# A change to a kernel

A Trainium2 kernel in Tile for eight cores. Each change is traced through the code before it is run; then its result is given, and at the end why.

## The inputs

From the reference program:

~~~python
kernel_name = 'mk_cond_seq_d2_seqx_r4_787b85'
~~~

The reference program's inputs, by name, type and shape, before any split over the cores:

~~~text
x: bfloat16 [2, 1024, 288]
cond_1152: bfloat16 [2, 288]
L0_cond_W_qkv: bfloat16 [288, 864]
L0_cond_b_qkv: bfloat16 [864]
L0_cond_W_proj: bfloat16 [288, 288]
L0_cond_b_proj: bfloat16 [288]
L0_cond_W_fc1: bfloat16 [288, 1152]
L0_cond_b_fc1: bfloat16 [1152]
L0_cond_W_fc2: bfloat16 [1152, 288]
L0_cond_b_fc2: bfloat16 [288]
L0_cond_W_ada: bfloat16 [288, 1728]
L0_cond_b_ada: bfloat16 [1728]
L1_cond_w_adaln: bfloat16 [288, 1728]
L1_cond_b_adaln: bfloat16 [1728]
L1_cond_w_qkv: bfloat16 [288, 864]
L1_cond_b_qkv: bfloat16 [864]
L1_cond_w_proj: bfloat16 [288, 288]
L1_cond_b_proj: bfloat16 [288]
L1_cond_w_gate: bfloat16 [288, 4]
L1_cond_w1: bfloat16 [4, 288, 1152]
L1_cond_b1: bfloat16 [4, 1152]
L1_cond_w2: bfloat16 [4, 1152, 288]
L1_cond_b2: bfloat16 [4, 288]
~~~

## The kernel

This version passes the check below.

~~~python
import concourse.bass as bass
import concourse.tile as tile
from concourse import mybir
from concourse.libnrt import PhysicalAddress, logical_to_physical_core_id
from concourse.masks import make_identity
F32 = mybir.dt.float32
F16 = mybir.dt.float16
BF16 = mybir.dt.bfloat16
ACTF = mybir.ActivationFunctionType
OP = mybir.AluOpType
AX = mybir.AxisListType
PSUM = bass.MemoryType.PSUM
SHIFT = 30.0
DEN_MIN, DEN_MAX = 1e-28, 1e30
QS = 18 ** -0.5
KV_V = 512
KV_W = 512 + 304
GELU = ACTF.Gelu_apprx_tanh
GELU_C = 0.7978845608028654
def input_shard_spec():
    return {"x": ("core_a", ("core_b", "hbm"), None), "cond_1152": ("core_a", None)}
def chip_peers(arm):
    node = arm.node_id_4
    base = arm.logical % 128 - arm.logical % 8
    addr = [PhysicalAddress.from_phys(logical_to_physical_core_id(base + r, node, trn_type="TRN2"))
            for r in range(8)]
    return arm.logical % 8, addr
def kk(k):
    return 97 if k == 2 else 96
def kernel(tc, ins, outs):
    nc = tc.nc
    with tc.tile_pool(name="w", bufs=1) as W, tc.tile_pool(name="act", bufs=1) as A, \
            tc.tile_pool(name="tmp", bufs=3) as T, \
            tc.tile_pool(name="ps_s", bufs=2, space=PSUM) as PS, \
            tc.tile_pool(name="ps_o", bufs=1, space=PSUM) as PO, \
            tc.tile_pool(name="ps_m", bufs=2, space=PSUM) as PM:
        with tc.manual_schedule(engines={mybir.EngineType.PE, mybir.EngineType.Activation, mybir.EngineType.DVE,
                                        mybir.EngineType.Pool}):
            Kernel(tc, nc, ins, outs[0], W, A, T, PS, PO, PM).run()
class Kernel:
    def __init__(self, tc, nc, ins, out, W, A, T, PS, PO, PM):
        self.tc, self.nc, self.ins, self.out = tc, nc, ins, out
        self.W, self.A, self.T, self.PS, self.PO, self.PM = W, A, T, PS, PO, PM
        self.gate_dep = None
        self.last_gelu = None
    def mps(self, dt=F32, n=512):
        return self.PM.tile([128, n], dt, name="ps_m", tag="m")
    def order(self, later, earlier, sync=False):
        self.tc.add_manual_dep(
            later.ins, earlier.ins.name,
            mybir.DependencyInfo(mybir.DependencyClass.Sync if sync else mybir.DependencyClass.NoSync,
                                 mybir.DependencyReason.DATA), reason="order")
    def dma(self, eng, out, in_):
        d = eng.dma_start(out=out, in_=in_)
        if self.gate_dep is not None:
            self.order(d, self.gate_dep, sync=True)
        return d
    def load_aug(self, eng, name, w, b, n, tag=None):
        t = self.W.tile([97, 3, n], BF16, name=name, tag=tag or name)
        self.dma(eng, t[0:96, :, :], w.rearrange("(k p) n -> p k n", p=96))
        self.dma(eng, t[96:97, 2, :], b)
        return t
    def load_qkv(self, l, w, b, engs):
        wr = w.rearrange("(k p) n -> p k n", p=96)
        with self.nc.allow_non_contiguous_dma(reason="16 short runs per bias row"):
            for i in range(2):
                self.dma(engs[1], self.wqk[l][96:97, 2, i, :, :].rearrange("p q (h d) -> p (q h) d", d=32)[:, :, 0:18],
                         b[None, 288 * i:288 * (i + 1)].rearrange("o (h d) -> o h d", d=18))
        self.dma(engs[0], self.qkv_w[l][0:96, :, 0:576], wr[:, :, 0:576])
        self.dma(engs[0], self.qkv_w[l][0:96, :, 576:864], wr[:, :, 576:864])
        self.dma(engs[1], self.qkv_w[l][96:97, 2, 576:864], b[None, 576:864])
    def clear_qk(self, l, eng):
        w = self.wqk[l]
        eng.memset(w[96:97, 2], 0.0)
        for i, v in enumerate((-SHIFT / QS, 1.0)):
            eng.memset(w[96:97, 2, i, :, :].rearrange("p q (h d) -> p (q h) d", d=32)[:, :, 18:19], v)
        eng.memset(w[0:96], 0.0)
    def pad_qk(self, l, engs, parts=(0, 1)):
        w, src = self.wqk[l], self.qkv_w[l]
        for n, (i, q) in enumerate((i, q) for i in parts for q in range(4)):
            engs[n % len(engs)].tensor_copy(
                w[0:96, :, i, q, :].rearrange("p k (h d) -> p k h d", d=32)[:, :, :, 0:18],
                src[0:96, :, i * 288 + q * 72:i * 288 + (q + 1) * 72].rearrange("p k (h d) -> p k h d", d=18))
    def act_set_exp(self):
        p = self.nc.scalar.preload_act_table_set("exp_and_others")
        if self.last_gelu is not None:
            self.order(p, self.last_gelu)
    def ln_stats(self, src):
        nc, T = self.nc, self.T
        st = T.tile([128, 6], F32, name="st", tag="st")
        mv = T.tile([128, 2], F32, name="mv", tag="mv")
        rs = T.tile([128, 1], F32, name="rs", tag="rs")
        nc.vector.bn_stats(st[:], src)
        nc.vector.bn_aggr(mv[:], st[:])
        nc.vector.tensor_scalar(rs[:], mv[:, 1:2], 1e-6, None, OP.add)
        nc.gpsimd.tensor_tensor(rs[:], rs[:], self.mhalf[:], OP.pow)
        return mv, rs
    def ln_stats2(self, x):
        nc, T = self.nc, self.T
        st = T.tile([128, 2, 6], F32, name="st2", tag="st2", bufs=1)
        mv = T.tile([128, 2, 2], F32, name="mv2", tag="mv2", bufs=1)
        rs = T.tile([128, 2], F32, name="rs2", tag="rs2", bufs=1)
        for t in range(2):
            nc.vector.bn_stats(st[:, t, :], x[:, t, :])
        for t in range(2):
            nc.vector.bn_aggr(mv[:, t, :], st[:, t, :])
        nc.vector.tensor_scalar(rs[:], mv[:, :, 1], 1e-6, None, OP.add)
        nc.gpsimd.tensor_tensor(rs[:], rs[:], self.mhalf[:].to_broadcast([128, 2]), OP.pow)
        return [(mv[:, t, :], rs[:, t:t + 1]) for t in range(2)]
    def ln_apply(self, src, xh, mr):
        return self.nc.vector.tensor_scalar(xh, src, mr[0][:, 0:1], mr[1][:], OP.subtract, OP.mult)
    def transposes(self, xh):
        ps = self.PM.tile([96, 3, 128], F16, name="ps_t", tag="m")
        for c in range(3):
            self.nc.tensor.transpose(ps[:, c, :], xh[:, c * 96:(c + 1) * 96], self.ident[:])
        return ps
    def modulate(self, ps, hT, ss, o, act_help):
        nc = self.nc
        for c in range(3):
            if act_help:
                nc.scalar.activation(hT[0:96, c, :], ps[:, c, :], ACTF.Identity,
                                     bias=ss[:, o + c:o + c + 1], scale=ss[:, o + 3 + c:o + 4 + c])
            else:
                nc.vector.tensor_scalar(hT[0:96, c, :], ps[:, c, :],
                                        ss[:, o + 3 + c:o + 4 + c], ss[:, o + c:o + c + 1], OP.mult, OP.add)
    def warm(self, n, pool=None, tag=None):
        ps = pool.tile([128, 512], F32, name="warm", tag=tag) if pool else self.mps()
        for _ in range(n):
            self.nc.tensor.matmul(ps[:], lhsT=self.zero[:, 0:128], rhs=self.zero[:], start=True, stop=True)
    def new_hT(self, name):
        t = self.A.tile([97, 3, 128], F16, name=name)
        self.nc.gpsimd.memset(t[96:97, 2, :], 1.0)
        return t
    def ada_cols(self, l, o, first=False):
        nc = self.nc
        w = self.ada_w[l]
        ss = self.ss[l]
        ps = self.PS.tile([128, 1024], F32, name="s_ps", tag="s") if first else self.mps()
        for jj in range(2):
            j = jj + o // 2
            for c in range(3):
                for k in range(3):
                    nc.tensor.matmul(ps[0:96, jj * 3 + c:jj * 3 + c + 1],
                                     lhsT=w[0:kk(k), k, j * 288 + c * 96:j * 288 + c * 96 + 96],
                                     rhs=self.sc[0:kk(k), k:k + 1], start=(k == 0), stop=(k == 2))
        nc.vector.tensor_copy(ss[:, o:o + 3], ps[0:96, 0:3])
        nc.vector.tensor_scalar(ss[:, o + 3:o + 6], ps[0:96, 3:6], 1.0, None, OP.add)
    def ada_gate(self, l, j, dt=F32):
        nc = self.nc
        ps = self.mps()
        for k in range(3):
            nc.tensor.matmul(ps[:, 0:288], lhsT=self.scb[0:kk(k), k, :],
                             rhs=self.ada_w[l][0:kk(k), k, j * 288:(j + 1) * 288], start=(k == 0), stop=(k == 2))
        gt = self.W.tile([128, 288], dt, name="g%d_%d" % (l, j), tag="g%d%d" % (l, j))
        nc.vector.tensor_copy(gt[:], ps[:, 0:288])
        return gt
    def k_proj(self, l, t, hT, engs, pool=None, tag=None):
        nc = self.nc
        for p, e in enumerate(engs):
            n = 4 // len(engs)
            ps = pool.tile([128, 512], F32, name="k_ps", tag=tag) if pool else self.mps()
            for i in range(n):
                for k in range(3):
                    nc.tensor.matmul(ps[:, i * 128:(i + 1) * 128], lhsT=self.wqk[l][0:kk(k), k, 1, n * p + i, :],
                                     rhs=hT[0:kk(k), k, :], start=(k == 0 and i == 0), stop=(k == 2),
                                     skip_group_check=True)
            dst = self.kv[l][t][0][:, p * n * 128:(p + 1) * n * 128]
            if e is nc.scalar:
                nc.scalar.copy(dst, ps[:, 0:128 * n])
            else:
                nc.vector.tensor_copy(dst, ps[:, 0:128 * n])
    def v_proj(self, l, t, hT):
        nc = self.nc
        ps = self.mps()
        for k in range(3):
            nc.tensor.matmul(ps[:, 0:288], lhsT=hT[0:kk(k), k, :], rhs=self.qkv_w[l][0:kk(k), k, 576:864],
                             start=(k == 0), stop=(k == 2))
        nc.vector.tensor_copy(self.kv[l][t][0][:, KV_V:].rearrange("p (h d) -> p h d", d=19)[:, :, 0:18],
                              ps[:, 0:288].rearrange("p (h d) -> p h d", d=18))
    def q_proj(self, l, t, hT, act, wide=False):
        nc = self.nc
        for p in range(2):
            ps = self.PS.tile([128, 1024], F32, name="q_ps", tag="s") if wide else self.mps()
            for i in range(2):
                for k in range(3):
                    nc.tensor.matmul(ps[:, i * 128:(i + 1) * 128], lhsT=self.wqk[l][0:kk(k), k, 0, 2 * p + i, :],
                                     rhs=hT[0:kk(k), k, :], start=(k == 0 and i == 0), stop=(k == 2),
                                     skip_group_check=True)
            for j in range(4):
                r = slice(32 * j, 32 * j + 32)
                dst, src = self.qm[t][r, j, 2 * p:2 * p + 2, :], ps[r, 0:256].rearrange("p (q n) -> p q n", n=128)
                if p in act:
                    nc.scalar.copy(dst, src)
                else:
                    nc.vector.tensor_copy(dst, src)
    def exchange(self, l, ts):
        tc = self.tc
        recv = [self.kv[l][t][j] for j in range(1, 4) for t in ts]
        with tc.collective(replica_groups=[list(range(8))], shared_outs=[t[:] for t in recv], sems=4) as cc:
            passed = cc.remote_sem_update_broadcast(cc.sems[3]).ins
            for arm in tc.SwitchCoreId([mybir.EngineType.Pool], n=512):
                r, addr = chip_peers(arm)
                for j in range(1, 4):
                    pa = addr[r - r % 4 + (r - j) % 4]
                    for t in ts:
                        cc.remote_dma(self.kv[l][t][j][:], self.kv[l][t][0][:], remote_sem=cc.sems[j - 1],
                                      pid=pa.pnc, routing_id=pa.rid, dma_engine_mask=0xffff)
            for j in range(1, 4):
                cc.wait_inc(cc.sems[j - 1], 16 * len(ts), acquire=[self.kv[l][t][j][:] for t in ts])
            cc.wait_inc(cc.sems[3], passed.remote_sem_inc(), acquire=[self.kv[l][ts[-1]][3][:]])
    def S(self, u):
        nc = self.nc
        l, qt, halves = self.units[u]
        sp = self.PS.tile([128, 2, 512], F32, name="s_ps", tag="s")
        for i, (q, (j, kt)) in enumerate(halves):
            nc.tensor.matmul(sp[:, i, :], lhsT=self.kv[l][kt][j][:, q * 128:(q + 1) * 128],
                             rhs=self.qm[qt][:, :, q, :], start=True, stop=True)
        pt = self.T.tile([128, 2, 512], BF16, name="pt", tag="pt", bufs=3)
        nc.scalar.activation(pt[:], sp[:], ACTF.Exp, scale=QS)
        self.pts[u] = pt
    def PV(self, u):
        nc = self.nc
        l, qt, halves = self.units[u]
        pt = self.pts.pop(u)
        n = self.seen.get((l, qt), 0)
        if n == 0:
            self.o_ps[l, qt] = self.PO.tile([128, 512], F32, name="o_ps%d" % qt, tag="o%d" % qt)
        o = self.o_ps[l, qt]
        last = None
        for i, (q, (j, kt)) in enumerate(halves):
            for jh in range(4):
                h = 4 * q + jh
                last = nc.tensor.matmul(
                    o[:, h * 19:(h + 1) * 19], lhsT=pt[:, i, jh * 128:(jh + 1) * 128],
                    rhs=self.kv[l][kt][j][:, KV_V + h * 19:KV_V + (h + 1) * 19],
                    start=(n == 0 and jh == 0 and i == 0), stop=(n == 15), skip_group_check=True)
        self.seen[l, qt] = n + 1
        return last
    def range_check(self, l, t):
        nc, T = self.nc, self.T
        den = self.o_ps[l, t][:, 0:304].rearrange("p (h d) -> p h d", d=19)[:, :, 18]
        low = T.tile([128, 16], F32, name="low", tag="low", bufs=2)
        good = T.tile([128, 16], F32, name="good", tag="good", bufs=2)
        cnt = T.tile([128, 1], F16, name="cntg", tag="cntg", bufs=2)
        nc.vector.tensor_scalar(low[:], den, DEN_MIN, None, OP.is_ge)
        nc.vector.scalar_tensor_tensor(good[:], den, DEN_MAX, low[:], OP.is_le, OP.mult)
        with nc.allow_low_precision(reason="a count of at most 16 is exact in fp16"):
            nc.vector.tensor_reduce(cnt[:], good[:], AX.X, OP.add)
        return cnt
    def range_flag(self, cnt):
        nc = self.nc
        ps = self.mps()
        nc.tensor.matmul(ps[:, 0:1], lhsT=self.ones[:], rhs=cnt[:], start=True, stop=True)
        flag = self.T.tile([1, 1], mybir.dt.int32, name="flag", tag="flag", bufs=2)
        nc.vector.tensor_scalar(flag[:], ps[0:1, 0:1], 2047.5, None, OP.is_lt)
        return flag
    def true_max_attention(self, l, t):
        tc, nc, T = self.tc, self.nc, self.T
        o = self.o_ps[l, t]
        sp = self.PS.tile([128, 8, 128], F32, name="s_ps", tag="s")
        pT = self.PM.tile([128, 1024], BF16, name="ps_t", tag="m")
        buf = T.tile([128, 36 * 128], BF16, name="hmall", tag="hmall", bufs=2)
        mx = T.tile([128, 2], F32, name="mx", tag="mx", bufs=1)
        pf, pf2 = buf[:, 0:1024], buf[:, 1024:2048]
        qmf = self.qm[t][:].rearrange("p j q n -> p (j q n)")
        pe, dve, act = self.sems[l, t]
        with tc.tile_critical(name="true_max_%d_%d" % (l, t), sync_engine=mybir.EngineType.PE, no_gpsimd_drain=True):
            E = mybir.EngineType
            engs = [E.PE, E.DVE, E.Activation]
            nc.tensor.matmul(o[:, 0:304], lhsT=self.zero[:, 0:128], rhs=self.zero[:, 0:304],
                             start=True, stop=True, skip_group_check=True)
            with nc.Fori(0, 4, engines=engs) as q, nc.Fori(0, 4, engines=engs) as jh:
                n = q * 4 + jh
                nc.tensor.wait_ge(act, n)
                for i in range(8):
                    mm = nc.tensor.matmul(sp[:, i, :], lhsT=qmf[:, bass.ds((jh * 4 + q) * 128, 128)],
                                          rhs=self.kv[l][i % 2][i // 2][:, bass.ds(q * 128, 128)],
                                          start=(i % 4 == 0), stop=True, skip_group_check=True)
                mm.then_inc(pe, 1)
                nc.vector.wait_ge(pe, n * 3 + 1)
                nc.vector.tensor_reduce(mx[:, 0:1], sp[:], AX.XY, OP.max).then_inc(dve, 1)
                nc.vector.wait_ge(dve, n * 3 + 1)
                nc.vector.tensor_scalar(mx[:, 1:2], mx[:, 0:1], -QS, None, OP.mult).then_inc(dve, 1)
                nc.scalar.wait_ge(dve, n * 3 + 2)
                nc.scalar.activation(pf, sp[:].rearrange("p i n -> p (i n)"), ACTF.Exp, bias=mx[:, 1:2],
                                     scale=QS).then_inc(act, 1)
                nc.tensor.wait_ge(act, n + 1)
                for i in range(8):
                    mm = nc.tensor.transpose(pT[:, i * 128:(i + 1) * 128], pf[:, i * 128:(i + 1) * 128],
                                             self.ident_b[:])
                mm.then_inc(pe, 1)
                nc.vector.wait_ge(pe, n * 3 + 2)
                nc.vector.tensor_copy(pf2, pT[:]).then_inc(dve, 1)
                nc.tensor.wait_ge(dve, n * 3 + 3)
                for i in range(8):
                    mm = nc.tensor.matmul(o[:, bass.ds(n * 19, 19)], lhsT=pf2[:, i * 128:(i + 1) * 128],
                                          rhs=self.kv[l][i % 2][i // 2][:, bass.ds(n * 19 + KV_V, 19)],
                                          start=False, stop=(i == 7), skip_group_check=True)
                mm.then_inc(pe, 1)
    def attn_out(self, l, t, xres, xo, wp):
        nc = self.nc
        osb = self.T.tile([128, 288], F16, name="osb", tag="osb", bufs=2)
        rec = self.T.tile([128, 16], F32, name="rec", tag="rec")
        oT = self.oT[l][t]
        def normalize():
            ov = self.o_ps[l, t][:, 0:304].rearrange("p (h d) -> p h d", d=19)
            nc.vector.reciprocal(rec[:], ov[:, :, 18])
            nc.vector.tensor_tensor(osb[:].rearrange("p (h d) -> p h d", d=18), ov[:, :, 0:18],
                                    rec[:, :, None].to_broadcast([128, 16, 18]), OP.mult)
        def o_transpose():
            ps = self.PM.tile([72, 4, 128], F16, name="ps_t", tag="m")
            for c in range(4):
                nc.tensor.transpose(ps[:, c, :], osb[:, c * 72:(c + 1) * 72], self.ident[:])
            nc.vector.tensor_copy(oT[0:72, :, :], ps[:])
        def project():
            ps = self.mps()
            for c in range(4):
                n = 73 if c == 3 else 72
                nc.tensor.matmul(ps[:, 0:288], lhsT=oT[0:n, c, :], rhs=wp()[0:n, c, :], start=(c == 0), stop=(c == 3))
            nc.vector.tensor_tensor(xo[:], ps[:, 0:288], xres, OP.add)
        normalize()
        cnt = self.range_check(l, t)
        yield "norm", 1
        o_transpose()
        flag = self.range_flag(cnt)
        yield "oT", 1
        project()
        E = mybir.EngineType
        bad = nc.values_load(flag[:], engines=[E.PE, E.Activation, E.DVE])
        with self.tc.If(bad > 0):
            self.true_max_attention(l, t)
            normalize()
            o_transpose()
            project()
    def norm_T(self, src, hT, ss, o, gap, label, act_help=False, gap0=0):
        xh = self.T.tile([128, 288], F16, name="xh", tag="xh", bufs=2)
        mr = self.ln_stats(src)
        yield label, gap0
        self.ln_apply(src, xh[:], mr)
        yield label + "A", gap
        self.modulate(self.transposes(xh[:]), hT, ss, o, act_help)
        yield label + "T", 1
    def fc1_group(self, ps, w1, chunks, hT):
        nc = self.nc
        for i, c in enumerate(chunks):
            for k in range(3):
                nc.tensor.matmul(ps[:, i * 128:(i + 1) * 128], lhsT=w1[0:kk(k), k, c * 128:(c + 1) * 128],
                                 rhs=hT[0:kk(k), k, :], start=(k == 0 and i % 4 == 0), stop=(k == 2),
                                 skip_group_check=True)
    def fc2(self, w2, b2, hm, ps):
        nc = self.nc
        nc.tensor.matmul(ps[:, 0:288], lhsT=self.ones[:], rhs=b2[:], start=True, stop=False)
        for c in range(9):
            nc.tensor.matmul(ps[:, 0:288], lhsT=hm[:, c, :], rhs=w2[:, c, :], start=False, stop=(c == 8))
    def chain0(self, t):
        nc, A, T = self.nc, self.A, self.T
        x2 = A.tile([128, 288], F32, name="x2_%d" % t)
        yield from self.attn_out(0, t, self.xt[:, t, :], x2, lambda: self.G["wp0"])
        h2T = self.new_hT("h2T0_%d" % t)
        yield from self.norm_T(x2[:], h2T, self.ss[0], 6, 1, "proj")
        full = T.tile([128, 36, 128], F16, name="hmall", tag="hmall", bufs=2)
        hm = full[:, 0:9, :]
        if t == 0:
            v = full[:, 9:27, :].rearrange("p c n -> p (c n)").bitcast(F32).rearrange("p (c n) -> p c n", n=128)
            th = full[:, 27:36, :]
            for g in range(3):
                r = slice(3 * g, 3 * g + 3)
                ps = self.mps()
                self.fc1_group(ps, self.fc1, range(3 * g, 3 * g + 3), h2T)
                nc.vector.tensor_scalar(hm[:, r, :], ps[:, 0:384].rearrange("p (c n) -> p c n", n=128), 0.5, None,
                                        OP.mult)
                nc.vector.scalar_tensor_tensor(v[:, r, :], hm[:, r, :], 4 * 0.044715, hm[:, r, :], OP.mult, OP.mult)
                nc.vector.scalar_tensor_tensor(v[:, r, :], v[:, r, :], 1.0, hm[:, r, :], OP.add, OP.mult)
                yield "fc1%d" % g, 1
            for g in range(3):
                r = slice(3 * g, 3 * g + 3)
                nc.scalar.activation(th[:, r, :], v[:, r, :], ACTF.Tanh, scale=2 * GELU_C)
                yield "tanh%d" % g, 1
                nc.vector.scalar_tensor_tensor(hm[:, r, :], th[:, r, :], 1.0, hm[:, r, :], OP.add, OP.mult)
        else:
            for g in range(3):
                ps = self.mps()
                self.fc1_group(ps, self.fc1, range(3 * g, 3 * g + 3), h2T)
                self.last_gelu = nc.scalar.activation(hm[:, 3 * g:3 * g + 3, :],
                                                      ps[:, 0:384].rearrange("p (c n) -> p c n", n=128), GELU)
            self.act_set_exp()
        yield "gelu", 1
        ps = self.mps()
        self.fc2(self.w2g, self.b2g, hm, ps)
        x3 = A.tile([128, 288], F32, name="x3_%d" % t)
        nc.vector.tensor_tensor(x3[:], ps[:, 0:288], x2[:], OP.add)
        self.x3[t] = x3
        hT = self.new_hT("hT1_%d" % t)
        yield from self.norm_T(x3[:], hT, self.ss[1], 0, 1, "fc2")
        self.k_proj(1, t, hT, [nc.vector, nc.scalar])
        yield "k", 1
        self.v_proj(1, t, hT)
        self.exchange(1, [t])
        yield "v", 1
        self.q_proj(1, t, hT, (1,) if t else (0, 1))
        yield "q", 1
    def gating(self, hT):
        nc, T = self.nc, self.T
        lg = T.tile([128, 4], F32, name="lg", tag="lg")
        ps = self.mps()
        for k in range(3):
            nc.tensor.matmul(ps[:, 0:4], lhsT=hT[0:96, k, :], rhs=self.L1["gate"][:, k, :],
                             start=(k == 0), stop=(k == 2))
        nc.vector.tensor_copy(lg[:], ps[:, 0:4])
        cnt = T.tile([128, 4], F32, name="cnt", tag="cnt")
        cmp = T.tile([128, 4, 4], F32, name="cmp", tag="cmp")
        for j in range(4):
            lj = lg[:, j:j + 1]
            if j > 0:
                nc.vector.tensor_tensor(cmp[:, j, 0:j], lj.to_broadcast([128, j]), lg[:, 0:j], OP.is_gt)
            nc.vector.tensor_tensor(cmp[:, j, j:4], lj.to_broadcast([128, 4 - j]), lg[:, j:4], OP.is_ge)
        nc.vector.tensor_reduce(cnt[:], cmp[:].rearrange("p j e -> p e j"), AX.X, OP.add)
        sel = T.tile([128, 4], F32, name="sel", tag="sel")
        nc.vector.tensor_scalar(sel[:], cnt[:], 2.5, None, OP.is_lt)
        sl = T.tile([128, 4], F32, name="sl", tag="sl")
        nc.vector.tensor_tensor(sl[:], sel[:], lg[:], OP.mult)
        sm = T.tile([128, 1], F32, name="sm", tag="sm")
        nc.vector.tensor_reduce(sm[:], sl[:], AX.X, OP.add)
        d = T.tile([128, 4], F32, name="d", tag="d")
        nc.vector.tensor_scalar(d[:], lg[:], 2.0, sm[:], OP.mult, OP.subtract)
        nc.scalar.activation(d[:], d[:], ACTF.Tanh, scale=0.5)
        nc.vector.tensor_scalar(d[:], d[:], 0.5, 0.5, OP.mult, OP.add)
        cw = T.tile([128, 4], F32, name="cw", tag="cw")
        nc.vector.tensor_tensor(cw[:], d[:], sel[:], OP.mult)
        return cw
    def chain1(self, t, tail):
        nc, A, T, L1 = self.nc, self.A, self.T, self.L1
        x4 = A.tile([128, 288], F32, name="x4_%d" % t)
        yield from self.attn_out(1, t, self.x3[t][:], x4, lambda: self.G["wp1"])
        h2T = self.new_hT("h2T1_%d" % t)
        yield from self.norm_T(x4[:], h2T, self.ss[1], 6, 1 if tail else 3, "proj",
                               gap0=1 if tail else 0)
        hm = T.tile([128, 36, 128], F16, name="hmall", tag="hmall", bufs=2)
        acc = A.tile([128, 288], F32, name="acc%d" % t)
        def out_expert(e):
            pieces = [(0, 288)] if e < 3 else cuts
            for i, (a, b) in enumerate(pieces):
                ps = self.mps()
                for c in range(9):
                    nc.tensor.matmul(ps[:, 0:b - a], lhsT=hm[:, 9 * e + c, :], rhs=L1["w2"][e][:, c, a:b],
                                     start=(c == 0), stop=(c == 8))
                dst = acc[:] if e < 3 else fin[i][:]
                nc.vector.scalar_tensor_tensor(dst, ps[:, 0:b - a], cw[:, e:e + 1], acc[:, a:b], OP.mult, OP.add)
                if e == 3:
                    gather(i, a, b)
        def gather(i, a, b):
            n = b - a
            fall = A.tile([128, 8, n], BF16, name="fall%d%d" % (t, i))
            with self.tc.collective(replica_groups=[list(range(8))], shared_outs=[fall[:]], sems=1) as cc:
                inc = cc.remote_dma_broadcast_einops(fall[:], fin[i][:], remote_sem=cc.sems[0],
                                                     repeat="R p f -> S p R f")
                cc.wait_inc(cc.sems[0], inc, acquire=[fall[:]])
            of = self.out.rearrange("b (r t p) c -> p (b r) t c", t=2, p=128)
            nc.sync.dma_start(out=of[:, :, t, a:b], in_=fall[:])
        def bias2():
            ps = self.PM.tile([128, 128], F16, name="ps_t", tag="m")
            nc.tensor.transpose(ps[:], cwp[:], self.ident[:])
            cwT = T.tile([128, 128], F16, name="cwT", tag="cwT", bufs=1)
            nc.vector.tensor_copy(cwT[:], ps[:])
            return cwT
        def bias2_add(cwT):
            ps = self.mps()
            nc.tensor.matmul(ps[:, 0:288], lhsT=cwT[:], rhs=self.G["b2g"][:], start=True, stop=True)
            nc.vector.tensor_tensor(acc[:], ps[:, 0:288], x4[:], OP.add)
        def group(ps, c0, c1):
            for i, c in enumerate(range(c0, c1)):
                for k in range(3):
                    nc.tensor.matmul(ps[:, i * 128:(i + 1) * 128],
                                     lhsT=L1["w1"][c // 9][0:kk(k), k, (c % 9) * 128:(c % 9 + 1) * 128],
                                     rhs=h2T[0:kk(k), k, :], start=(k == 0 and i % 4 == 0), stop=(k == 2),
                                     skip_group_check=True)
        def gelu(c0, c1, src):
            self.last_gelu = nc.scalar.activation(hm[:, c0:c1, :], src, GELU)
        cw = self.gating(h2T)
        cwp = self.cwp[t]
        nc.vector.tensor_copy(cwp[:, 0:4], cw[:])
        cuts = [(0, 288)]
        fin = [A.tile([128, b - a], BF16, name="fin%d%d" % (t, i)) for i, (a, b) in enumerate(cuts)]
        yield 1
        c = 0
        while c < 36 and not self.attn_done:
            ps = self.mps()
            group(ps, c, c + 4)
            nc.vector.tensor_copy(hm[:, c:c + 4, :], ps[:].rearrange("p (c n) -> p c n", n=128))
            c += 4
            yield 2
        done = 0
        if c:
            gelu(0, c, hm[:, 0:c, :])
        cwT = None
        while done < 4:
            if c < 36:
                n = min(8, 36 - c)
                ps = self.PS.tile([128, 1024], F32, name="s_ps", tag="s")
                group(ps, c, c + n)
                gelu(c, c + n, ps[:, 0:128 * n].rearrange("p (c n) -> p c n", n=128))
                c += n
                if cwT is None:
                    cwT = bias2()
                yield 1
            if 9 * (done + 1) <= c - 8 or c == 36:
                if done == 0:
                    bias2_add(cwT)
                out_expert(done)
                done += 1
                yield 1
    def b2_rows(self, name):
        t = self.W.tile([128, 288], BF16, name=name)
        self.nc.gpsimd.memset(t[:], 0.0)
        return t
    def run(self):
        tc, nc, ins, W, A, T = self.tc, self.nc, self.ins, self.W, self.A, self.T
        p0, p1 = "L0_cond_", "L1_cond_"
        c_col = W.tile([96, 3], BF16, name="c_col")
        xt = self.xt = A.tile([128, 2, 288], BF16, name="xt")
        ada0 = W.tile([97, 3, 1728], BF16, name="ada0", tag="ada")
        self.ada_w = [ada0]
        self.qkv_w = [W.tile([97, 3, 864], BF16, name="qkv%d" % l) for l in range(2)]
        self.wqk = [W.tile([97, 3, 2, 4, 128], BF16, name="wqk%d" % l) for l in range(2)]
        self.ss = [W.tile([96, 12], F32, name="ss%d" % l) for l in range(2)]
        self.zero = W.tile([128, 512], F16, name="zero")
        self.mhalf = W.tile([128, 1], F32, name="mhalf")
        self.sc = W.tile([97, 3], F16, name="sc")
        self.qm = [A.tile([128, 4, 4, 128], F16, name="qm%d" % t) for t in range(2)]
        self.ident = W.tile([128, 128], F16, name="ident")
        wa = ins[p0 + "W_ada"].rearrange("(k p) n -> p k n", p=96)
        nc.sync.dma_start(out=xt[:], in_=ins["x"][0].rearrange("(t p) c -> p t c", p=128))
        with nc.allow_non_contiguous_dma(reason="tiny"):
            nc.scalar.dma_start(out=c_col[:], in_=ins["cond_1152"][0].rearrange("(k p) -> p k", p=96))
        nc.scalar.dma_start(out=ada0[0:96, :, 0:576], in_=wa[:, :, 0:576])
        nc.sync.dma_start(out=ada0[96:97, 2, :], in_=ins[p0 + "b_ada"][None, :])
        self.act_set_exp()
        nc.vector.memset(self.zero[:], 0.0)
        self.clear_qk(0, nc.vector)
        nc.vector.memset(self.mhalf[:], -0.5)
        nc.vector.memset(self.sc[:], 1.0)
        make_identity(nc, self.ident[:])
        self.ident_b = W.tile([128, 128], BF16, name="ident_b")
        self.load_qkv(0, ins[p0 + "W_qkv"], ins[p0 + "b_qkv"], [nc.scalar, nc.sync])
        self.warm(10)
        nc.gpsimd.memset(self.qm[0][:], 0.0)
        hT = [self.new_hT("hT0_%d" % t) for t in range(2)]
        xh = [T.tile([128, 288], F16, name="xh", tag="xh", bufs=2) for t in range(2)]
        ex = W.tile([96, 3], F32, name="ex")
        nc.scalar.activation(ex[:], c_col[:], ACTF.Exp, scale=-1.0)
        mr = self.ln_stats2(xt)
        nc.vector.tensor_scalar(ex[:], ex[:], 1.0, None, OP.add)
        nc.vector.reciprocal(ex[:], ex[:])
        nc.vector.tensor_tensor(self.sc[0:96, :], ex[:], c_col[:], OP.mult)
        for t in range(2):
            self.gate_dep = self.ln_apply(xt[:, t, :], xh[t][:], mr[t])
        self.dma(nc.sync, ada0[0:96, :, 576:1728], wa[:, :, 576:1728])
        self.pad_qk(0, [nc.gpsimd], (0,))
        self.ada_cols(0, 0, True)
        pt0 = [self.transposes(xh[t][:]) for t in range(2)]
        for t in range(2):
            self.modulate(pt0[t], hT[t], self.ss[0], 0, t == 1)
        self.pad_qk(0, [nc.vector], (1,))
        nc.gpsimd.memset(self.qm[1][:], 0.0)
        self.cwp = [A.tile([128, 128], F16, name="cwp%d" % t) for t in range(2)]
        for t in range(2):
            nc.gpsimd.memset(self.cwp[t][:], 0.0)
        self.scb = W.tile([97, 3, 128], F16, name="scb")
        nc.gpsimd.tensor_copy(self.scb[:], self.sc[:, :, None].to_broadcast([97, 3, 128]))
        self.kv = [[[A.tile([128, KV_W], F16, name="kv%d_%d_%d" % (l, t, j)) for j in range(4)]
                    for t in range(2)] for l in range(2)]
        for l in range(2):
            for t in range(2):
                nc.gpsimd.memset(self.kv[l][t][0][:, KV_V:], 1.0)
        self.oT = [[A.tile([73, 4, 128], F16, name="oT%d_%d" % (l, t)) for t in range(2)] for l in range(2)]
        self.ones = W.tile([128, 128], F16, name="ones")
        def load_proj(eng, l, w, b):
            t = W.tile([73, 4, 288], BF16, name="proj%d" % l, tag="proj")
            nc.gpsimd.memset(t[:], 0.0)
            self.dma(eng, t[0:72], w.rearrange("(k p) n -> p k n", p=72))
            self.dma(eng, t[72:73, 3, :], b)
            return t
        proj = [load_proj(nc.sync, 0, ins[p0 + "W_proj"], ins[p0 + "b_proj"][None, :])]
        fc2 = W.tile([128, 9, 288], BF16, name="fc2")
        self.dma(nc.sync, fc2[:], ins[p0 + "W_fc2"].rearrange("(k p) n -> p k n", p=128))
        b2_0 = self.b2_rows("b2_0")
        self.dma(nc.sync, b2_0[0:1, :], ins[p0 + "b_fc2"][None, :])
        L1 = self.L1 = {}
        G = self.G = {}
        self.x3 = [None, None]
        self.w2g = W.tile([128, 9, 288], F16, name="w2g")
        self.b2g = W.tile([128, 288], F16, name="b2g")
        def fold_gate(l, g):
            wp = W.tile([73, 4, 288], F16, name="wp%d" % l)
            for c in range(4):
                nc.gpsimd.tensor_tensor(wp[:, c, :], proj[l][:, c, :], g[0:73, :], OP.mult)
            return wp
        def hook_load(last):
            self.gate_dep = last
            self.fc1 = self.load_aug(nc.sync, "fc1", ins[p0 + "W_fc1"], ins[p0 + "b_fc1"][None, :], 1152)
            w = W.tile([97, 3, 1728], BF16, name="ada1", tag="ada")
            self.dma(nc.sync, w[0:96], ins[p1 + "w_adaln"].rearrange("(k p) n -> p k n", p=96))
            self.dma(nc.sync, w[96:97, 2, :], ins[p1 + "b_adaln"][None, :])
            self.ada_w.append(w)
            self.clear_qk(1, nc.gpsimd)
            self.load_qkv(1, ins[p1 + "w_qkv"], ins[p1 + "b_qkv"], [nc.sync, nc.sync])
            proj.append(load_proj(nc.sync, 1, ins[p1 + "w_proj"], ins[p1 + "b_proj"][None, :]))
            L1["gate"] = W.tile([96, 3, 4], BF16, name="wgate")
            self.dma(nc.sync, L1["gate"][:], ins[p1 + "w_gate"].rearrange("(k p) n -> p k n", p=96))
            L1["w1"], L1["w2"] = [], []
            self.b2r = self.b2_rows("b2_1")
            self.dma(nc.sync, self.b2r[0:4, :], ins[p1 + "b2"][:, :])
            for e in range(4):
                L1["w1"].append(self.load_aug(nc.sync, "w1_%d" % e, ins[p1 + "w1"][e], ins[p1 + "b1"][e:e + 1], 1152))
                t = W.tile([128, 9, 288], BF16, name="w2_%d" % e)
                self.dma(nc.sync, t[:], ins[p1 + "w2"][e].rearrange("(k p) n -> p k n", p=128))
                L1["w2"].append(t)
        def gate_msa0(last):
            G["wp0"] = fold_gate(0, self.ada_gate(0, 2))
        def gate_mlp0(last):
            g = self.ada_gate(0, 5)
            nc.gpsimd.tensor_tensor(self.b2g[:], b2_0[:], g[:], OP.mult)
            for c in range(9):
                nc.gpsimd.tensor_tensor(self.w2g[:, c, :], fc2[:, c, :], g[:], OP.mult)
        def pad1(last):
            self.pad_qk(1, [nc.gpsimd])
        def gate_msa1(last):
            G["wp1"] = fold_gate(1, self.ada_gate(1, 2))
        def gate_mlp1(last):
            g = self.ada_gate(1, 5, F16)
            G["b2g"] = W.tile([128, 288], F16, name="b2g1")
            nc.vector.tensor_tensor(G["b2g"][:], self.b2r[:], g[:], OP.mult)
            G["g1"] = g
        def fold_w2(e, c0, c1):
            w = L1["w2"][e]
            w16 = w[:].bitcast(F16)
            nc.vector.tensor_tensor(w16[:, c0:c1, :], w[:, c0:c1, :],
                                    G["g1"][:, None, :].to_broadcast([128, c1 - c0, 288]), OP.mult)
            if c1 == 9:
                L1["w2"][e] = w16
        U = self.units = []
        quads = range(4)
        def both(l, qt, k0, k1):
            return [(l, qt, [(q, k0), (q, k1)]) for q in quads]
        def single(l, qt, k):
            return [(l, qt, [(q, k), (q + 1, k)]) for q in (0, 2)]
        U += single(0, 0, (0, 0)) + single(0, 0, (0, 1))
        for j in range(1, 4):
            U += both(0, 0, (j, 0), (j, 1))
        for j in range(4):
            U += both(0, 1, (j, 0), (j, 1))
        for qt in range(2):
            for kt in range(2):
                U += single(1, qt, (0, kt)) + single(1, qt, (1, kt)) + both(1, qt, (2, kt), (3, kt))
        self.sems = {(l, t): [tc.alloc_semaphore("true_max_%s_%d_%d" % (n, l, t)) for n in ("pe", "dve", "act")]
                     for l in range(2) for t in range(2)}
        self.pts, self.seen, self.o_ps = {}, {}, {}
        self.attn_done = False
        N = len(U)
        hooks = {1: lambda last: self.ada_cols(0, 6), 2: gate_msa0, 3: gate_mlp0, 4: hook_load,
                 8: lambda last: self.q_proj(0, 1, hT[1], ()), 21: pad1, 25: lambda last: self.ada_cols(1, 0),
                 34: gate_msa1, 36: gate_mlp1, 46: lambda last: self.ada_cols(1, 6)}
        for e in range(4):
            hooks[38 + 2 * e] = lambda last, e=e: fold_w2(e, 0, 5)
            hooks[39 + 2 * e] = lambda last, e=e: fold_w2(e, 5, 9)
        c00, c01 = self.chain0(0), self.chain0(1)
        c10, c11 = self.chain1(0, False), self.chain1(1, True)
        steps = {
            15: [(c00, "norm")], 16: [(c00, "oT")], 17: [(c00, "proj"), (c00, "projA")], 19: [(c00, "projT")],
            20: [(c00, "fc10")], 21: [(c00, "fc11")], 22: [(c00, "fc12")], 23: [(c00, "tanh0")], 24: [(c00, "tanh1")],
            25: [(c00, "tanh2")], 26: [(c00, "gelu")], 27: [(c00, "fc2")], 28: [(c00, "fc2A")], 29: [(c00, "fc2T")],
            30: [(c00, "k"), (c00, "v")],
            31: [(c01, "norm"), (c00, "q"), (c01, "oT"), (c01, "proj"), (c01, "projA")],
            32: [(c01, "projT")], 33: [(c01, "gelu")], 35: [(c01, "fc2"), (c01, "fc2A")], 37: [(c01, "fc2T")],
            38: [(c01, "k"), (c01, "v")], 39: [(c01, "q")]}
        plan = [[c10, 47, 1]]
        need = {32, 40}
        def gap_of(d):
            return None if d is None else d[1] if isinstance(d, tuple) else d
        def advance(chain, label):
            while next(chain)[0] != label:
                pass
        self.q_proj(0, 0, hT[0], (1,), True)
        self.k_proj(0, 0, hT[0], [nc.vector, nc.scalar])
        self.k_proj(0, 1, hT[1], [nc.vector], self.PO, "o1")
        self.S(0)
        self.S(1)
        self.v_proj(0, 0, hT[0])
        self.v_proj(0, 1, hT[1])
        self.exchange(0, [0, 1])
        for l in range(2):
            for t in range(2):
                nc.gpsimd.memset(self.oT[l][t][:], 1.0)
        nc.gpsimd.memset(self.ones[:], 1.0)
        nc.gpsimd.tensor_copy(self.ident_b[:], self.ident[:])
        ahead = 2
        for u in range(N):
            while ahead < min(N, u + 3) and ahead not in need:
                self.S(ahead)
                ahead += 1
            last = self.PV(u)
            if u in hooks:
                hooks[u](last)
            for chain, label in steps.get(u, ()):
                if chain is None:
                    self.warm(label, self.PO, "o0")
                elif chain == "gelu_set":
                    nc.scalar.preload_act_table_set("gelu_apprx_tanh_and_others")
                else:
                    advance(chain, label)
            for st in plan:
                if st[1] <= u < N - 2:
                    for _ in range(st[2]):
                        st[1] = u
                        d = gap_of(next(st[0], None))
                        if d is None:
                            st[1] = N
                            break
                        if d > 1:
                            st[1] = u + d
                            break
            if u + 1 in need:
                need.remove(u + 1)
                while ahead < min(N, u + 3) and ahead not in need:
                    self.S(ahead)
                    ahead += 1
        self.attn_done = True
        rest = [c11, c10]
        while rest:
            d = gap_of(next(rest[0], None))
            if d is None:
                rest.pop(0)
            elif len(rest) > 1:
                for _ in range(d):
                    if next(rest[1], None) is None:
                        rest.pop(1)
                        break
~~~

## The check

Each version is built for the chip and then run in the instruction-level simulator with its race detector on. The run must end, and the outputs must be finite and agree with the reference within bounds. A version can fail by a data race, a semaphore race, a deadlock, NaN or inf, wrong values, a read of memory that it has not written, or a refusal by the build. The simulator fills memory that was never written with NaN and refuses most reads of bytes that still belong to an earlier tile. Tile gives a tile its slot at its first write; tiles of one tag take their slots in the order in which the code first writes them, while other ready work may be reordered; a deadlock over slots is found when the kernel is built.

## Change 1, to the kernel above

~~~diff
--- before.py
+++ after.py
@@ -658,7 +658,7 @@
         self.attn_done = False
         N = len(U)
         hooks = {1: lambda last: self.ada_cols(0, 6), 2: gate_msa0, 3: gate_mlp0, 4: hook_load,
-                 8: lambda last: self.q_proj(0, 1, hT[1], ()), 21: pad1, 25: lambda last: self.ada_cols(1, 0),
+                 8: lambda last: self.q_proj(0, 1, hT[1], ()), 21: pad1, 13: lambda last: self.ada_cols(1, 0),
                  34: gate_msa1, 36: gate_mlp1, 46: lambda last: self.ada_cols(1, 6)}
         for e in range(4):
             hooks[38 + 2 * e] = lambda last, e=e: fold_w2(e, 0, 5)
@@ -667,14 +667,14 @@
         c10, c11 = self.chain1(0, False), self.chain1(1, True)
         steps = {
             15: [(c00, "norm")], 16: [(c00, "oT")], 17: [(c00, "proj"), (c00, "projA")], 19: [(c00, "projT")],
-            20: [(c00, "fc10")], 21: [(c00, "fc11")], 22: [(c00, "fc12")], 23: [(c00, "tanh0")], 24: [(c00, "tanh1")],
-            25: [(c00, "tanh2")], 26: [(c00, "gelu")], 27: [(c00, "fc2")], 28: [(c00, "fc2A")], 29: [(c00, "fc2T")],
-            30: [(c00, "k"), (c00, "v")],
-            31: [(c01, "norm"), (c00, "q"), (c01, "oT"), (c01, "proj"), (c01, "projA")],
-            32: [(c01, "projT")], 33: [(c01, "gelu")], 35: [(c01, "fc2"), (c01, "fc2A")], 37: [(c01, "fc2T")],
+            20: [(c00, "fc10")], 21: [(c00, "fc11")], 22: [(c00, "fc12"), (c00, "tanh0")], 23: [(c00, "tanh1")],
+            24: [(c00, "tanh2")], 25: [(c00, "gelu"), (c00, "fc2"), (c00, "fc2A")], 28: [(c00, "fc2T")],
+            29: [(c00, "k")], 30: [(c00, "v")],
+            31: [(c01, "norm"), (c00, "q"), (c01, "oT"), (None, 1), (c01, "proj"), (c01, "projA")],
+            33: [(c01, "projT"), (c01, "gelu")], 34: [(c01, "fc2"), (c01, "fc2A")], 37: [(c01, "fc2T")],
             38: [(c01, "k"), (c01, "v")], 39: [(c01, "q")]}
         plan = [[c10, 47, 1]]
-        need = {32, 40}
+        need = {32: 31, 33: 31, 40: 38}
         def gap_of(d):
             return None if d is None else d[1] if isinstance(d, tuple) else d
         def advance(chain, label):
@@ -695,7 +695,7 @@
         nc.gpsimd.tensor_copy(self.ident_b[:], self.ident[:])
         ahead = 2
         for u in range(N):
-            while ahead < min(N, u + 3) and ahead not in need:
+            while ahead < min(N, u + 3) and need.get(ahead, -1) < u:
                 self.S(ahead)
                 ahead += 1
             last = self.PV(u)
@@ -719,11 +719,9 @@
                         if d > 1:
                             st[1] = u + d
                             break
-            if u + 1 in need:
-                need.remove(u + 1)
-                while ahead < min(N, u + 3) and ahead not in need:
-                    self.S(ahead)
-                    ahead += 1
+            while ahead < min(N, u + 3) and need.get(ahead, u + 1) <= u:
+                self.S(ahead)
+                ahead += 1
         self.attn_done = True
         rest = [c11, c10]
         while rest:
~~~

### Trace

1. The diff, hunk by hunk.
   - Hooks: `self.ada_cols(1, 0)` moves from key 25 to key 13. It touches `ada_w[1]`, `sc`, one `m` PSUM tile and `ss[1][:, 0:6]`.
   - Steps: chain `c00` is repacked (`tanh0` to 22, `gelu`/`fc2`/`fc2A` to 25, `fc2T` to 28, `k` to 29, `v` stays at 30). Chain `c01` moves `projT` to 33 and `fc2`/`fc2A` to 34. A new entry `(None, 1)` at 31 reaches `self.warm(label, self.PO, "o0")`, which touches PSUM tag `o0`.
   - `need` becomes the dict `{32: 31, 33: 31, 40: 38}`.
   - Both `while ahead` loops get new conditions. They touch tags `s` (2 slots) and `pt` (3 slots).

2. Unit numbering, for the later steps. Query tile (0,0) has 2+2+12 = 16 units, 0..15. Tile (0,1) has 16..31. Each layer-1 query tile has 2·(2+2+4) = 16, giving 32..47 and 48..63, so N = 64. Units 32 and 33 read `kv[1][0][0]`; 34 and 35 read j=1; 36..39 read j=2,3; 40 and 41 read `kv[1][1][0]`; 42 and 43 read `kv[1][1][1]`.

3. Hook key 13: does it collide, and does `ada_w[1]` exist by then? The keys are 1, 2, 3, 4, 8, 13, 21, 34, 36, 46 and 38..45, so 13 is unique. `self.ada_w.append(w)` runs in `hook_load` at u=4, so the name resolves at u=13. The bytes come from the two sync DMAs into `w[0:96]` and `w[96:97, 2, :]`. The matmuls read `w[0:kk(k), k, ...]`, so row 96 is read only for k=2, where it was loaded. Tile supplies the wait from DMA to matmul.

4. Could PE, held at u=13 for that load, close a cycle? The tile has tag `ada` with one slot, so its first write needs `ada0` released. The last `ada0` readers are `ada_cols(0, 6)` at u=1 and the gates at u=2 and u=3. The DMA also waits on `gate_dep`, the PV of u=4. Neighbouring sync loads wait on Pool memsets of hook 4 and on the `proj` slot, freed by `fold_gate(0, ...)` at hook 2. Pool work ahead of those memsets needs exchange 0 and gate copies from hooks 2 and 3. Nothing in that chain needs PE or DVE work from u≥13, so the stall costs time only.

5. The `ss[1]` consumer: `modulate` inside `norm_T(x3[:], hT, self.ss[1], 0, ...)` runs at label `fc2T`, now u=28. The write at u=13 precedes it. The later write at hook 46 covers columns 6..11 only. No read of unwritten columns results.

6. Label order for `c00`. `advance` would exhaust the generator if a label came out of sequence. The yields are norm, oT, proj, projA, projT, fc10, fc11, fc12, tanh0, tanh1, tanh2, gelu, fc2, fc2A, fc2T, k, v, q. The table visits them at 15, 16, 17, 17, 19, 20, 21, 22, 22, 23, 24, 25, 25, 25, 28, 29, 30, 31. For `c01`: norm, oT, proj, projA at 31; projT, gelu at 33; fc2, fc2A at 34; fc2T at 37; k, v at 38; q at 39. Both match exactly.

7. Does the repacking hold more slots of a tag at once? `xh` has 2 slots. The `c00` tile lives 25..28, the `c01` projection tile 31..33, and the next 34..37; at most one is live. The PSUM tag `m` is never carried across a yield in `chain0`: each `ps` is consumed before the yield. `hmall` goes to the buffer of (0,0) at 17, `full` of `c00`, the buffer of (0,1) at 31, then `full` of `c01`. By 31 the `c00` tile was last read by `fc2` at 25, so two slots suffice.

8. Inputs of the earlier steps. `fc2` at 25 reads `w2g` and `b2g`, written on Pool at hook 3. `k` at 29 reads `wqk[1]`, padded by `pad1` at hook 21 and cleared in hook 4. `hT1_0` gets its row of ones from `new_hT` in the step at 25 and its other rows at 28, ahead of `k`. Every producer is earlier in code, and the dependencies cover different engines.

9. The new warm matmul at u=31. Does it overwrite a live accumulator? `o_ps[0, 0]` holds tag `o0` last. Its readers are `normalize`, `range_check` and the `If` of `attn_out(0, 0)`, all emitted by label `proj` at u=17. `o_ps[1, 0]` is created in `PV(32)`, where n is 0, after step 31. So the order of first writes is `o_ps[0,0]`, warm, `o_ps[1,0]`, and each predecessor has no accessor left to come. The chain being advanced around it, `c01`, works on `o1`, another bank. PSUM rises by nothing: 4 banks for `s`, 2 for `o0`/`o1`, 2 for `m`.

10. The warm matmul's bits and operands. It reads `zero` as F16, memset on DVE at the start, with N=512 into one bank. It leaves set bits, which would matter if `PV(32)` began without a clear. `start=(n == 0 and jh == 0 and i == 0)` makes its first matmul clear; the Trainium skill's PSUM page says such a matmul clears bits across the whole bank, and the other heads then overwrite. The tile is never read, like that of `self.warm(10)`, so no stale value leaks. The call sits between `oT` and `proj`, outside the `If` body.

11. The S scheduler by hand. At u=0, `ahead` = 2 and `need.get(2, -1)` = -1 < 0, so S(2) is issued. At u=29 start S(31) is issued. At u=30 start 31 < 30 is false for unit 32, and the end loop's 31 <= 30 is false. At u=31 the end loop gives S(32) and S(33), then stops at bound 34. This follows step 31, where `c00` `q` wrote `qm[0]`; K came at 29. At u=32 start S(34) goes out, and unit 32 is there for `PV(32)`.

12. The crossing at 40. At u=37 start S(39) is issued. At u=38 start 38 < 38 is false. The end loop issues S(40) after `k` and `v` of `c01`, then bound 41 stops it. At u=39 start S(41) is issued, at u=40 S(42), which reads `kv[1][1][1]`; its exchange was emitted at 38. `pts` therefore always holds the popped unit.

13. Does S(40), one iteration earlier, read something written later? It reads `kv[1][1][0]` K columns from `k_proj` at 38, and `qm[0]`, last written at 31. Step 39 writes `qm[1]`, which only units 48 and up read. `pt` holds 39, 40, and 41 at u=39 start: three slots, enough.

14. ACT tables: `projT` and `gelu` both at 33 keep `act_set_exp` after `last_gelu`, in ACT program order. The S exponentials emitted before and after it do not depend on it for data.

15. Forecast. No fault emerged on any place. The riskiest new access is the warm write into tag `o0`; the u=17 end of the `o_ps[0,0]` accesses and the `start` of `PV(32)` close it. Next is S(40) at u=38, closed by `38: [(c01, "k"), (c01, "v")]` running before the end loop. The version should pass.

Verdict before the run: it passes the check (chance of passing: 92 in 100).

### Result

The version passed the check.

## Why change 1 passed

A near version read memory that it had not written, or went out of bounds:

~~~text
concourse.bass_interp.WorkerFailure: Worker process crashed during simulation: 1 (exit code 1), 2 (exit code 1), 3 (exit code 1), 4 (exit code 1), 5 (exit code 1), 6 (exit code 1), 7 (exit code 1), 8 (exit code 1)
Worker 1 raised RuntimeError: Attempt to read data for sbuf tensor kv1_1_0_248 (id: 45) accessed memory that's uninitialized
(The other workers' errors are in this exception's `raised`, and on stderr.)
~~~

From that version to this one:

~~~diff
--- before.py
+++ after.py
@@ -675,5 +675,5 @@
             38: [(c01, "k"), (c01, "v")], 39: [(c01, "q")]}
         plan = [[c10, 47, 1]]
-        need = {32}
+        need = {32: 31, 33: 31, 40: 38}
         def gap_of(d):
             return None if d is None else d[1] if isinstance(d, tuple) else d
@@ -696,5 +696,5 @@
         ahead = 2
         for u in range(N):
-            while ahead < min(N, u + 3) and ahead not in need:
+            while ahead < min(N, u + 3) and need.get(ahead, -1) < u:
                 self.S(ahead)
                 ahead += 1
@@ -720,9 +720,7 @@
                             st[1] = u + d
                             break
-            if u + 1 in need:
-                need.remove(u + 1)
-                while ahead < min(N, u + 3) and ahead not in need:
-                    self.S(ahead)
-                    ahead += 1
+            while ahead < min(N, u + 3) and need.get(ahead, u + 1) <= u:
+                self.S(ahead)
+                ahead += 1
         self.attn_done = True
         rest = [c11, c10]
~~~

The rule is the check's own, and the near version's message shows it: a version can fail by a read of SBUF that nothing has written. The tightest place is unit 40, the first of `single(1, 0, (0, 1))`. `S(40)` uses `self.kv[l][kt][j][:, q * 128:(q + 1) * 128]`, the K columns of `kv[1][1][0]`. The early `memset` fills only `KV_V:` onward, so `k_proj`, run in step `38: [(c01, "k"), (c01, "v")]`, is their first writer.

In the near version `need = {32}` was emptied at u=31. At the top of u=38 the bound is 41, and `ahead not in need` let `S(40)` be emitted before `PV(38)` and before the steps of 38. Tile then has no earlier write of those columns to order it after. The message names `kv1_1_0_248`, the buffer of `kv[1][1][0]`, and `S(40)` is the only read of it that the near version emits before `k_proj`.

Here `40: 38` with `need.get(ahead, -1) < u` gives 38 < 38, false, at the top. Only the closing loop's `need.get(ahead, u + 1) <= u`, after the steps, emits `S(40)`. The kernel before the change was protected by 40 in `need = {32, 40}`, which held `S(40)` until the end of u=39.

On a chip. No chip run of this version is shown, and a pass in the simulator leaves that open.

The trace in hindsight. The forecast was right. Steps 12 and 13 decided it: the top loop at u=38 refuses 40, and the closing loop emits `S(40)` after `k_proj` of `c01`. The near version's run confirms that this is the edge that breaks.

Step 13 is false in "Step 39 writes `qm[1]`, which only units 48 and up read": units 16 to 31 and `true_max_attention` with t=1 read it too. Those of layer 0 are emitted by u=31, before the rewrite at 39, so the conclusion stands.

The pass settles, in the simulator, the doubt of step 9 over the warm write to `o0`, and, when the kernel is built, that of step 4 over a slot cycle through `ada`. Step 4's claim about PE and DVE was argued, not listed instruction by instruction.

To carry over. When a change moves producer steps or the look-ahead rule of a software pipeline in Tile, run the look-ahead by hand at the unit that first reads each new buffer. Check that the read is emitted after the writing step in code order, within the same iteration too.
